# A change to a kernel

A Trainium2 kernel in raw Bass. Each change is traced through the code before it is run; then its result is given, and at the end why.

## The inputs

From the reference program:

~~~python
kernel_name = 'mk_seq_postln_d1_jaxref_r8_02c4b4'
_drawn_inputs = setup_inputs
def setup_inputs(seed: int=0):
    np.random.seed(seed)
    _w = jnp.asarray
    def _L0_attn_setup():
        import jax, jax.numpy as jnp
        import numpy as np
        DIM = 128
        HEADS = 16
        DIM_HEAD = DIM // HEADS
        LATENT = DIM // 4
        SCALE = DIM_HEAD ** (-0.5)
        key = jax.random.key(seed)
        ks = jax.random.split(key, 8)
        B, S = (2, 256)
        init = lambda k, shape, fan_in: jax.random.normal(k, shape, jnp.float32) * fan_in ** (-0.5)
        return {'x': jax.random.normal(ks[0], (B, S, DIM), jnp.float32), 'Wq': init(ks[1], (DIM, DIM), DIM), 'bq': jnp.zeros((DIM,), jnp.float32), 'Wl': init(ks[2], (DIM, LATENT), DIM), 'bl': jnp.zeros((LATENT,), jnp.float32), 'Wk': init(ks[3], (LATENT, DIM), LATENT), 'bk': jnp.zeros((DIM,), jnp.float32), 'Wv': init(ks[4], (LATENT, DIM), LATENT), 'bv': jnp.zeros((DIM,), jnp.float32), 'Wo': init(ks[5], (DIM, DIM), DIM), 'bo': jnp.zeros((DIM,), jnp.float32)}
    _L0_attn_in = _L0_attn_setup()
    def _L0_ffn_setup():
        import jax, jax.numpy as jnp
        import numpy as np
        B, L, H, E, FF, C = (4, 256, 128, 8, 512, 2)
        key = jax.random.key(seed)
        ks = jax.random.split(key, 6)
        s = 0.02
        return {'x': jax.random.normal(ks[0], (B, L, H), dtype=jnp.float32), 'Wg': jax.random.normal(ks[1], (H, E), dtype=jnp.float32) * s, 'W1': jax.random.normal(ks[2], (E, H, FF), dtype=jnp.float32) * s, 'b1': jnp.zeros((E, FF), dtype=jnp.float32), 'W2': jax.random.normal(ks[3], (E, FF, H), dtype=jnp.float32) * s, 'b2': jnp.zeros((E, H), dtype=jnp.float32)}
    _L0_ffn_in = _L0_ffn_setup()
    _d = {'L0_attn_x': _L0_attn_in['x'], 'L0_attn_Wq': _L0_attn_in['Wq'], 'L0_attn_bq': _L0_attn_in['bq'], 'L0_attn_Wl': _L0_attn_in['Wl'], 'L0_attn_bl': _L0_attn_in['bl'], 'L0_attn_Wk': _L0_attn_in['Wk'], 'L0_attn_bk': _L0_attn_in['bk'], 'L0_attn_Wv': _L0_attn_in['Wv'], 'L0_attn_bv': _L0_attn_in['bv'], 'L0_attn_Wo': _L0_attn_in['Wo'], 'L0_attn_bo': _L0_attn_in['bo'], 'L0_ffn_Wg': _L0_ffn_in['Wg'], 'L0_ffn_W1': _L0_ffn_in['W1'], 'L0_ffn_b1': _L0_ffn_in['b1'], 'L0_ffn_W2': _L0_ffn_in['W2'], 'L0_ffn_b2': _L0_ffn_in['b2']}
    _x0 = _d['L0_attn_x']
    _d['L0_attn_x'] = jax.random.normal(jax.random.fold_in(jax.random.key(seed), 1), (16, 256, 128), dtype=_x0.dtype)
    del _x0
    return _d
def setup_inputs(seed=0):
    import zlib
    import numpy as np
    out = dict(_drawn_inputs(seed))
    spreads = {'L0_attn_bq': (0.0, 0.436),
     'L0_attn_bl': (0.0, 0.1),
     'L0_attn_bk': (0.0, 0.8),
     'L0_attn_bv': (0.0, 0.1),
     'L0_attn_bo': (0.0, 0.1),
     'L0_ffn_b1': (0.0, 0.427),
     'L0_ffn_b2': (0.0, 0.1)}
    factors = {}
    for name, (base, spread) in spreads.items():
        noise = np.random.default_rng([zlib.crc32(name.encode()), seed]).standard_normal(out[name].shape)
        drawn = base * np.exp(spread * noise) if base else spread * noise
        out[name] = jnp.asarray(drawn.astype(out[name].dtype))
    for name, factor in factors.items():
        out[name] = (out[name] * factor).astype(out[name].dtype)
    return out
~~~

## The kernel

This version passes the check below. Parts that the changes do not touch are left out, as marked.

~~~python
from contextlib import ExitStack
import concourse.bass as bass
from concourse import mybir
P = 128
ALU = mybir.AluOpType
ACT = mybir.ActivationFunctionType
AX = mybir.AxisListType.X
F32 = mybir.dt.float32
F32R = mybir.dt.float32r
BF16 = mybir.dt.bfloat16
F16 = mybir.dt.float16
I32 = mybir.dt.int32
U32 = mybir.dt.uint32
BATCHES, SEQ, D = 16, 256, 128
HEADS, DH, LATENT = 16, 8, 32
EXPERTS, FF = 8, 512
TOKENS = BATCHES * SEQ
CAPACITY = TOKENS * 2 // EXPERTS
TILES = TOKENS // P
PAIRS = BATCHES // 2
NPART = TILES * EXPERTS
SCALE = DH ** -0.5
EPS = 1e-5
NR = NG = 4
TERMS = 3
GATED = D + EXPERTS
CHUNKS = CAPACITY // P
SEARCH_STEPS = 12
FBLK = FF // P
HOT_PARTS = 8
ID_BASE = TOKENS // 2
PREP_AT = {0: "xT", 1: "q", 2: "latent", 4: "k", 12: "v"}
MAX_AT = {3: "max3", 6: "max0", 9: "max1", 13: "max2"}
TAIL_AT = {5: "norm", 8: "oT", 10: "y", 14: "xcT", 15: "logits"}
BANK = {"xT": 0, "q": 1, "latent": 0, "max3": 1, "k": 0, "norm": 1, "max0": 0, "oT": 1, "max1": 0, "y": 1, "v": 0,
        "max2": 1, "xcT": 0, "logits": 1}
READS = {"latent": "xT", "q": "xT", "k": "latent", "v": "latent", "oT": "norm", "y": "oT", "logits": "xcT"}
OFFSET, SLOT = [0, DH + 1, 2 * (DH + 1), 0], [0, 0, 0, 1]
FIRST_BANK = [k % 3 for k in range(HEADS - 1)] + [1]
FIRST_AGO = [next(a for a in range(1, 5) if FIRST_BANK[(k - a) % HEADS] == FIRST_BANK[k]) for k in range(HEADS)]
def half_jobs(prep, this, nxt, tail):
    jobs = {}
    if prep:
        jobs.update(PREP_AT)
    jobs.update({s: j for s, j in MAX_AT.items() if (this if j == "max3" else nxt)})
    if tail:
        jobs.update(TAIL_AT)
    return sorted(jobs.items())
def uses(jobs):
    return [sum(BANK[j] == bank for j in jobs) for bank in range(2)]
PROLOGUE = list(PREP_AT.values()) + ["max0", "max1", "max2"]
FIRST = [half_jobs(True, True, True, False), half_jobs(False, True, True, True)]
MIDDLE = [half_jobs(True, True, True, True), half_jobs(False, True, True, True)]
LAST = [half_jobs(False, True, True, True), half_jobs(False, True, False, True)]
N_FIRST, N_MIDDLE, N_LAST = (uses([j for h in body for _, j in h]) for body in (FIRST, MIDDLE, LAST))
BASE_FIRST = uses(PROLOGUE)
BASE_MIDDLE = [b + n for b, n in zip(BASE_FIRST, N_FIRST)]
BASE_LAST = [b + (PAIRS - 2) * n for b, n in zip(BASE_MIDDLE, N_MIDDLE)]
BASE_END = [b + n for b, n in zip(BASE_LAST, N_LAST)]
def numbers(jobs, base):
    base, out = list(base), {}
    for job in jobs:
        out[job] = base[BANK[job]]
        base[BANK[job]] = base[BANK[job]] + 1
    return out
class Half:
    def __init__(self, n, side, first=False, last=False):
        self.n, self.side, self.b = n, side, 2 * n + side
        self.prep = side == 0 and not last
        self.nxt = not (last and side == 1)
        self.prev = not (first and side == 0)
        self.ahead = not last
        body = FIRST if first else LAST if last else MIDDLE
        base = BASE_FIRST if first else BASE_LAST if last else [
            b + (n - 1) * k for b, k in zip(BASE_MIDDLE, N_MIDDLE)]
        before = uses([j for _, j in body[0]]) if side else [0, 0]
        self.side_0 = numbers([j for _, j in body[0]], base)
        self.uses = numbers([j for _, j in body[side]], [b + k for b, k in zip(base, before)])
        self.jobs = dict(body[side])
        self.after = (side + 1) % 2
        self.after_pair = n + side
def passed(engine, waits):
    engine.sem_inc(waits, 1)
def run_pairs(engine, body, last_pairs=1):
    for side in range(2):
        body(Half(0, side, first=True))
    with engine.Fori(1, PAIRS - last_pairs) as n:
        for side in range(2):
            body(Half(n, side))
    for n in range(PAIRS - last_pairs, PAIRS):
        for side in range(2):
            body(Half(n, side, last=(n == PAIRS - 1)))
def post_ln_layer(nc, x, Wq, bq, Wl, bl, Wk, bk, Wv, bv, Wo, bo, Wg, W1, b1, W2, b2, out):
    with ExitStack() as ctx:
        def sb(name, shape, dt=F32):
            return ctx.enter_context(nc.sbuf_tensor(name, shape, dt))
        def psum(name, shape):
            return ctx.enter_context(nc.psum_tensor(name, shape, F32))
        def sem(name):
            return ctx.enter_context(nc.semaphore(name))
        q_split = nc.dram_tensor("q_split", [PAIRS, NR, TERMS, DH, NG, 2, SEQ], F32, kind="Internal").ap()
        k_split = nc.dram_tensor("k_split", [PAIRS, NR, TERMS, DH, NG, 2, SEQ], F32, kind="Internal").ap()
        x1_table = nc.dram_tensor("x1_table", [TOKENS, GATED], F32, kind="Internal").ap()
        summed = nc.dram_tensor("summed", [TOKENS, D], F32, kind="Internal").ap()
        token_list = nc.dram_tensor("token_list", [EXPERTS, CAPACITY], U32, kind="Internal").ap()
# ... lines 106 to 126 left out
        rows = sb("rows", [P, TILES, GATED])
        x_pair, xT = sb("x_pair", [P, 4, D]), sb("xT", [P, 2 * SEQ])
        latT = sb("latT", [LATENT + 1, 2 * SEQ])
        kq_full = sb("kq_full", [P, 2, 2 * SEQ])
# ... lines 131 to 143 left out
        o_nat, oT = sb("o_nat", [P, 2, D]), sb("oT", [P, SEQ])
        resid, xc = sb("resid", [P, 2, D]), sb("xc", [P, 2, D])
        stats, mean_var = sb("stats", [P, 2, 6]), sb("mean_var", [P, 2, 2])
        xcT = sb("xcT", [P, SEQ])
        xc_all = sb("xc_all", [P, TILES, D])
        var_all, rstd = sb("var_all", [P, TILES]), sb("rstd", [P, TILES])
        logits = sb("logits", [P, TILES, EXPERTS])
# ... lines 151 to 154 left out
        job_full, job_free = [sem(f"job_full{i}") for i in range(2)], [sem(f"job_free{i}") for i in range(2)]
# ... lines 156 to 224 left out
        block = ctx.enter_context(nc.Block())
        def last_free(engine, job, uses_of):
            number = uses_of[job]
            if not (type(number) is int and number == 0):
                engine.wait_ge(job_free[BANK[job]], number)
        def made(engine, job, uses_of):
            engine.wait_ge(job_full[BANK[job]], uses_of[job] + 1)
        def copied_out(engine, job, uses_of):
            engine.wait_ge(job_free[BANK[job]], uses_of[job] + 1)
        x_tiled = x.rearrange("b (s p) d -> p (b s) d", p=P)
        summed_rows = summed.rearrange("(p t) d -> p t d", p=P)
        out_rows = out.rearrange("b s d -> (b s) d").rearrange("(p t) d -> p t d", p=P)
        N_WEIGHTS, N_LATE = 8, 5
        QT = TILES // 4
        @block.sync
        def _(sp):
# ... lines 241 to 253 left out
            def store_split(pair):
                for cut, parts, dram in ((q_cut, (q_hi, q_hi, q_lo), q_split), (k_cut, (k_hi, k_lo, k_hi), k_split)):
                    sp.wait_ge(cut, pair + 1)
                    for t, part in enumerate(parts):
                        sp.dma_start(dram[pair, :, t].rearrange("r d g s i -> r (d g s i)"),
                                     part[:].bitcast(F32)).then_inc(split_stored, 16)
            def load_k(pair, side):
                for r in range(NR):
                    sp.dma_start(k_first[32 * r + DH:32 * r + 32, side].rearrange("p g i -> p (g i)").bitcast(F32),
                                 k_split[pair, r, :, :, :, side].rearrange("t d g i -> (t d) g i")
                                 ).then_inc(k_first_in[side], 16)
            def load_x(pair):
                sp.dma_start(x_pair[:], x_tiled[:, bass.ds(4 * pair, 4)]).then_inc(x_pair_in, 16)
            def load_q(pair, side, r):
                sp.dma_start(q_stack[32 * r + DH:32 * r + 32, side, r].rearrange("p g i -> p (g i)").bitcast(F32),
                             q_split[pair, r, :, :, :, side].rearrange("t d g i -> (t d) g i")).then_inc(q_in[r], 16)
            def load_shift(job, uses_of, side):
                r = int(job[3])
                copied_out(sp, job, uses_of)
                sp.dma_start(q_stack[32 * r:32 * r + 1, side, r].rearrange("p g i -> p (g i)").bitcast(F32),
                             shift_t[:, r, :].bitcast(F32)).then_inc(shift_in[r], 16)
            STORES = 16 * 2 * TERMS
            sp.wait_ge(consts_set, 6)
            store_split(0)
            in_prologue = numbers(PROLOGUE, [0, 0])
            copied_out(sp, "xT", in_prologue)
            load_x(1)
            sp.wait_ge(split_stored, STORES)
            for side in range(2):
                load_k(0, side)
                for r in range(NR):
                    if side:
                        sp.wait_ge(q_in[r], 16)
                    load_q(0, side, r)
            for r in range(3):
                load_shift(f"max{r}", in_prologue, 0)
            def half(h):
                load_shift("max3", h.uses, h.side)
                if h.prep:
                    store_split(h.n + 1)
                if h.nxt:
                    load_shift("max0", h.uses, h.after)
                if h.side and (type(h.n) is not int or h.n < PAIRS - 2):
                    copied_out(sp, "xT", h.side_0)
                    load_x(h.n + 2)
                if h.ahead:
                    if h.prep:
                        sp.wait_ge(split_stored, STORES * (h.n + 2))
                    sp.wait_ge(first_full, 16 * (h.b + 1))
                    sp.wait_ge(k_kept, h.b + 1)
                    load_k(h.n + 1, h.side)
                for r in range(NR):
                    if h.ahead:
                        sp.wait_ge(second_full, 16 * h.b + 4 * r + 4)
                        load_q(h.n + 1, h.side, r)
                    if r < 2 and h.nxt:
                        load_shift(f"max{r + 1}", h.uses, h.after)
            def load_expert(e, side):
                sp.dma_start(w1_buf[:, side], W1[e]).then_inc(w_in[side], 16)
                sp.dma_start(w2_buf[:, side], W2[e].rearrange("(c f) h -> f c h", f=P)).then_inc(w_in[side], 16)
            for side in range(2):
                load_expert(side, side)
            run_pairs(sp, half, last_pairs=2)
            sp.wait_ge(rows_scaled, TILES)
            sp.dma_start(summed.rearrange("(t p) d -> p t d", p=P), rows[:, :, 0:D]).then_inc(sum_out, 16)
            sp.wait_ge(gates_made, 1)
            sp.dma_start(x1_table.rearrange("(t p) d -> p t d", p=P), rows[:]).then_inc(table_out, 16)
            sp.wait_ge(found, 1)
            sp.dma_start(token_list.rearrange("(q e) (a b) -> (e a) q b", q=2, b=32), picked[:]).then_inc(list_out, 16)
            sp.wait_ge(list_out, 16)
            sp.dma_start(index[:], token_list.rearrange("e (p c) -> p e c", c=CHUNKS)).then_inc(index_in, 16)
            with sp.Fori(1, EXPERTS // 2) as n:
                for side in range(2):
                    sp.wait_ge(down_full, 4 * (n - 1) + 2 * (side + 1))
# ... lines 328 to 337 left out
        def _(pool):
            g = nc.gpsimd
            g.memset(ident[:], 0.0).then_inc(hi_done, 1)
            pool.wait_ge(hi_done, 1)
            g.affine_select(out=ident[:], in_=ident[:], compare_op=ALU.not_equal, fill=1.0, base=0,
                            pattern=[[-1, P]], channel_multiplier=1).then_inc(consts_set, 1)
            g.memset(ones[:], 1.0).then_inc(consts_set, 1)
# ... lines 345 to 353 left out
            def split(uses_of):
                for job, full, hi, lo_, done in (("q", q_full, q_hi, q_lo, q_cut), ("k", k_full, k_hi, k_lo, k_cut)):
                    copied_out(pool, job, uses_of)
                    passed(pool, pool_waits)
                    g.tensor_tensor(lo_[:], full, hi[:].bitcast(F32), ALU.subtract).then_inc(done, 1)
            def copy_v(batch, side):
                passed(pool, pool_waits)
                src = v_stage[:, 2 * side:2 * side + 2].rearrange("p j (h d) -> p j h d", h=HEADS)
                for r in range(NR):
                    heads = slice(NG * r, NG * r + NG)
                    g.tensor_copy(v_ones[:, side, :, heads, OFFSET[r]:OFFSET[r] + DH], src[:, :, heads]).then_inc(v_ready, 1)
            def keep_centred(batch):
                pool.wait_ge(centred, 2 * batch + 2)
                passed(pool, pool_waits)
                g.tensor_copy(xc_all[:, bass.ds(2 * batch, 2)], xc[:]).then_inc(xc_kept, 1)
            g.iota(part_i[:], pattern=[[0, 2]], base=0, channel_multiplier=1).then_inc(indices_set, 1)
            g.iota(col_i[:, 0], pattern=[[0, 16], [1, EXPERTS]], base=0, channel_multiplier=0).then_inc(indices_set, 1)
            g.iota(col_i[:, 1], pattern=[[1, 16], [0, EXPERTS]], base=0, channel_multiplier=0).then_inc(indices_set, 1)
            g.iota(iota32_i[:], pattern=[[1, 32]], base=0, channel_multiplier=0).then_inc(indices_set, 1)
            g.iota(token_i[:], pattern=[[P, TILES]], base=-ID_BASE, channel_multiplier=1).then_inc(indices_set, 1)
            g.memset(ones_b[:], 1.0).then_inc(indices_set, 1)
            pool.wait_ge(indices_set, 6)
# ... lines 376 to 383 left out
            g.tensor_tensor(rows[:, :, 0:D], rows[:, :, 0:D], bo_all[:].unsqueeze(1).to_broadcast([P, TILES, D]),
                            ALU.add).then_inc(rows_biased, 1)
            def half(h):
                if h.side == 0:
                    if h.prev:
                        pool.wait_ge(pv_done, 4 * h.b)
                    copy_v(h.b + 1, 1)
                    if h.prep:
                        split(h.uses)
                elif h.ahead:
                    pool.wait_ge(pv_done, 4 * h.b)
                    copied_out(pool, "v", h.side_0)
                    copy_v(h.b + 1, 0)
                if h.prev:
                    keep_centred(h.b - 1)
# ... lines 399 to 408 left out
            def gather(n, side, again):
# ... lines 410 to 417 left out
                for c in range(CHUNKS):
                    g.indirect_dma_start(taken[:, side, c], None, x1_table,
                                         bass.IndirectOffsetOnAxis(ap=from_index[:, side, c:c + 1], axis=0)
                                         ).then_inc(taken_in[2 * side + c // 4], 16)
            def scatter(n, side, first=False):
                e = 2 * n + side
                if not (type(n) is int and n == 0):
                    pool.wait_ge(added[side], 16 * CHUNKS * n)
                    passed(pool, pool_waits)
                g.tensor_copy(to_index[:, side], index[:, bass.ds(e, 1)].rearrange("p o c -> p (o c)")).then_inc(to_set, 1)
                pool.wait_ge(to_set, e + 1)
                if not first:
                    before = 16 * CHUNKS * (n if side == 0 else n + 1)
                    pool.wait_ge(added[1 - side], before)
                for c in range(CHUNKS):
                    pool.wait_ge(y_made, 8 * e + c + 1)
                    passed(pool, pool_waits)
                    g.indirect_dma_start(summed, bass.IndirectOffsetOnAxis(ap=to_index[:, side, c:c + 1], axis=0),
                                         y_out[:, side, c], None, compute_op=ALU.add).then_inc(added[side], 16)
            gather(0, 0, False)
            gather(0, 1, False)
            for side in range(2):
                gather(1, side, True)
                scatter(0, side, first=(side == 0))
            with pool.Fori(2, EXPERTS // 2) as n:
                for side in range(2):
                    gather(n, side, True)
                    scatter(n - 1, side)
            for side in range(2):
                scatter(EXPERTS // 2 - 1, side)
        @block.scalar
        def _(act):
            s = nc.scalar
            act.wait_ge(weights_in, 16 * N_WEIGHTS)
            act.dma_start(rows[:, :, 0:D], x_tiled).then_inc(rows_in, 16)
            def evacuate(job, uses_of):
                if job not in ("xT", "latent", "k", "q", "v", "oT", "xcT"):
                    return
                made(act, job, uses_of)
                bank = ps_job[:, BANK[job]]
                if job == "xT":
                    ins = s.copy(xT[:], bank)
                elif job == "latent":
                    ins = s.activation(latT[0:LATENT], bank[0:LATENT], ACT.Identity, bias=bl_col[:, 0:1])
                elif job in ("k", "q"):
                    full, hi, col = (k_full, k_hi, bk_col) if job == "k" else (q_full, q_hi, bq_col)
                    s.activation(hi[:], bank, ACT.Identity, bias=col[:, 0:1])
                    ins = s.activation(full, bank, ACT.Identity, bias=col[:, 0:1])
                elif job == "v":
                    ins = s.copy(v_stage[:].rearrange("p a b -> p (a b)"), bank)
                elif job == "oT":
                    ins = s.copy(oT[:], bank[:, 0:SEQ])
                else:
                    ins = s.copy(xcT[:], bank[:, 0:SEQ])
                ins.then_inc(job_free[BANK[job]], 1)
            def keep_k(pair, side):
                act.wait_ge(k_first_in[side], 64 * (pair + 1))
                s.activation(k_second[:, side], k_first[:, side], ACT.Identity,
                             bias=shift_rows[:, 0:1]).then_inc(k_kept, 1)
# ... lines 477 to 479 left out
            act.wait_ge(shift_ones, 1 + NR)
            in_prologue = numbers(PROLOGUE, [0, 0])
            for job in PROLOGUE:
                evacuate(job, in_prologue)
            keep_k(0, 0)
            def half(h):
                for k in range(HEADS):
                    r, gg = divmod(k, NG)
                    head = 16 * h.b + k
                    if k in h.jobs:
                        job = h.jobs[k]
                        if job in ("k", "q"):
                            act.wait_ge(k_cut if job == "k" else q_cut, h.n + 1)
                            act.wait_ge(split_stored, 16 * 2 * TERMS * (h.n + 1))
                        if job == "v":
                            act.wait_ge(v_ready, NR * (h.b + 2))
                        evacuate(job, h.uses)
                    act.wait_ge(second_full, head + 1)
                    if gg == 0 and (h.prev or r >= 2):
                        act.wait_ge(pv_done, 4 * h.b + r - 1)
                    s.activation(probs[:, 4 * (r % 2) + gg], ps_second[:, k % 2], ACT.Exp,
                                 scale=SCALE).then_inc(exp_done, 1)
                    if k == 5 and h.nxt:
                        keep_k(h.after_pair, h.after)
                    if k == 15:
                        act.wait_ge(pv_done, 4 * h.b + 3)
                        if h.prev:
                            made(act, "norm", h.uses)
                        s.copy(oT_raw[:, 0], ps_pv[:, 0]).then_inc(o_copied, 1)
# ... lines 509 to 523 left out
            def gelu(n, blk):
                for f in range(FBLK):
                    act.wait_ge(up_full, 16 * n + 4 * blk + f + 1)
                    if f == 0 and not (type(n) is int and blk < 2):
                        act.wait_ge(down_full, 4 * n + blk - 1)
                    passed(act, act_waits)
                    s.activation(hT[:, blk % 2, f], ps_up[:, f], ACT.Gelu,
                                 bias=b1_cols[:, bass.ds(FBLK * (2 * n + blk // 2) + f, 1)]).then_inc(gelu_done, 1)
            for blk in range(4):
                gelu(0, blk)
            with act.Fori(1, EXPERTS // 2) as n:
                for blk in range(4):
                    gelu(n, blk)
            def normalise(q):
                act.wait_ge(f_biased, q + 1)
                for t in range(QT * q, QT * (q + 1)):
                    s.activation(xc_all[:, t], xc_all[:, t], ACT.Identity, scale=f_rstd[:, t:t + 1],
                                 bias=f_bias[:, t:t + 1]).then_inc(f_done, 1)
# ... lines 542 to 549 left out
        def _(pe):
# ... lines 551 to 554 left out
            pe.wait_ge(latent_one, 1)
            for i in range(2):
                mm = t_.matmul(ps_pv[:, 0, i:i + 1], bias_perm[:, i], ones[0:1, 0:1], start=True, stop=True)
            mm.then_inc(bias_made, 1)
            def run_job(job, uses_of, batch, tail_batch=None):
                last_free(pe, job, uses_of)
                if job in READS:
                    copied_out(pe, READS[job], uses_of)
                bank = ps_job[:, BANK[job]]
                if job == "xT":
                    pe.wait_ge(x_pair_in, 16 * (batch + 1))
                    for c in range(4):
                        mm = t_.transpose(bank[:, c * P:(c + 1) * P], x_pair[:, c], ident[:])
                elif job == "latent":
                    mm = t_.matmul(bank[0:LATENT, :], wl[:], xT[:], start=True, stop=True)
                elif job == "k":
                    mm = t_.matmul(bank, wk[:], latT[0:LATENT], start=True, stop=True)
                elif job == "q":
                    mm = t_.matmul(bank, wq[:], xT[:], start=True, stop=True)
                elif job == "v":
                    for c in range(4):
                        o = bank[:, c * D:(c + 1) * D]
                        mm = t_.matmul(o, latT[:, c * P:(c + 1) * P], wv[:], start=True, stop=True)
                elif job.startswith("max"):
                    r = int(job[3])
                    pe.wait_ge(first_free, 16 * batch + 4 * (r + 1))
                    mm = t_.transpose(bank[0:2 * NG, 0:P], row_max[:, r], ident[:])
                elif job == "norm":
                    pe.wait_ge(o_copied, 2 * tail_batch + 2)
                    for i in range(2):
                        for slot_ in range(2):
                            mm = t_.transpose(bank[:, (2 * i + slot_) * P:(2 * i + slot_ + 1) * P],
                                              oT_raw[:, slot_, i * P:(i + 1) * P], ident[:])
                elif job == "oT":
                    for i in range(2):
                        mm = t_.transpose(bank[:, i * P:(i + 1) * P], o_nat[:, i], ident[:])
                elif job == "y":
                    for i in range(2):
                        o = bank[:, i * D:(i + 1) * D]
                        mm = t_.matmul(o, oT[:, i * P:(i + 1) * P], wo[:], start=True, stop=True)
                elif job == "xcT":
                    pe.wait_ge(centred, 2 * tail_batch + 2)
                    for i in range(2):
                        mm = t_.transpose(bank[:, i * P:(i + 1) * P], xc[:, i], ident[:])
                else:
                    for i in range(2):
                        mm = t_.matmul(bank[:, i * EXPERTS:(i + 1) * EXPERTS], xcT[:, i * P:(i + 1) * P], wg[:],
                                       start=True, stop=True)
                mm.then_inc(job_full[BANK[job]], 1)
            def first_pass(batch, side, pair, k, fresh):
                r, gg = divmod(k, NG)
                if k == 0:
                    pe.wait_ge(k_first_in[side], 64 * (pair + 1))
                if gg == 0:
                    pe.wait_ge(q_in[r], 16 * (batch + 1))
                if not (fresh and k < 3):
                    pe.wait_ge(first_free, 16 * batch + k - FIRST_AGO[k] + 1)
                for i in range(2):
# ... lines 613 to 616 left out
            def pv(batch, side, r):
                for j in range(2):
                    for gg in range(NG):
                        mm = t_.matmul(ps_pv[32 * gg:32 * gg + 32, SLOT[r]], v_ones[:, side, j, NR * r + gg],
                                       probs[:, 4 * (r % 2) + gg, j * SEQ:(j + 1) * SEQ],
                                       start=(j == 0 and r in (0, 3)), stop=(j == 1 and r in (2, 3)),
                                       tile_position=(0, 32 * gg), skip_group_check=True)
                mm.then_inc(pv_done, 1)
            in_prologue = numbers(PROLOGUE, [0, 0])
            for job in PREP_AT.values():
                run_job(job, in_prologue, 0)
            pe.wait_ge(bias_out, 1)
            for k in range(HEADS):
                if k in MAX_AT and MAX_AT[k] != "max3":
                    run_job(MAX_AT[k], in_prologue, 0)
                first_pass(0, 0, 0, k, True)
            def half(h):
                for k in range(HEADS):
                    r, gg = divmod(k, NG)
                    if k in h.jobs:
                        job = h.jobs[k]
                        if job == "xT":
                            run_job(job, h.uses, h.n + 1)
                        elif job == "max3":
                            run_job(job, h.uses, h.b)
                        else:
                            run_job(job, h.uses, h.b + 1, h.b - 1)
                    if h.nxt:
                        first_pass(h.b + 1, h.after, h.after_pair, k, False)
                    if k == 0:
                        pe.wait_ge(k_kept, h.b + 1)
                    if gg == 0:
                        pe.wait_ge(shift_in[r], 16 * (h.b + 1))
                    if h.prev or k >= 2:
                        pe.wait_ge(exp_done, 16 * h.b + k - 1)
                    for j in range(2):
                        mm = t_.matmul(ps_second[:, k % 2, j * SEQ:(j + 1) * SEQ],
                                       k_second[:, h.side, gg, j * P:(j + 1) * P],
                                       q_stack[:, h.side, r, gg], start=True, stop=True)
                    mm.then_inc(second_full, 1)
                    if k == 2 and h.prev:
                        pe.wait_ge(exp_done, 16 * h.b)
                        pe.wait_ge(o_copied, 2 * h.b - 1)
                        pv(h.b - 1, 1 - h.side, 3)
                    if k in (6, 10, 14):
                        group = k // 4 - 1
                        pe.wait_ge(exp_done, 16 * h.b + 4 * (group + 1))
                        if group == 0:
                            pe.wait_ge(v_ready, NR * (h.b + 1))
                            if h.prev:
                                pe.wait_ge(o_copied, 2 * h.b)
                        pv(h.b, h.side, group)
            run_pairs(pe, half)
            pe.wait_ge(exp_done, 16 * BATCHES)
            pe.wait_ge(o_copied, 2 * BATCHES - 1)
            pv(BATCHES - 1, 1, 3)
            at_end = numbers(TAIL_AT.values(), BASE_END)
            for job in TAIL_AT.values():
                run_job(job, at_end, None, BATCHES - 1)
            dv = [0]
            def dve_step(n=1):
                dv[0] += n
                pe.wait_ge(dve_a, dv[0])
# ... lines 680 to 723 left out
            mm.then_inc(pe_a, 1)
            def turn(n, blk):
                side, hb = divmod(blk, 2)
                pe.wait_ge(taken_in[blk], 64 * (n + 1))
                if not (type(n) is int and n == 0 and blk == 0):
                    pe.wait_ge(turned_copied, 4 * n + blk)
                for c in range(4):
                    mm = t_.transpose(ps_turn[:, c * P:(c + 1) * P], taken[:, side, 4 * hb + c, 0:D], ident[:])
                mm.then_inc(turned, 1)
            def up(n, blk, fs):
                side = blk // 2
                if fs[0] == 0:
                    if blk % 2 == 0:
                        pe.wait_ge(w_in[side], 32 * (n + 1))
                    pe.wait_ge(turned_copied, 4 * n + blk + 1)
                for f in fs:
                    if not (type(n) is int and n == 0 and blk == 0):
                        pe.wait_ge(gelu_done, 16 * n + 4 * blk + f - 3)
                    t_.matmul(ps_up[:, f], w1_buf[:, side, f * P:(f + 1) * P], takenT[:, blk % 2],
                              start=True, stop=True).then_inc(up_full, 1)
            def down(n, blk, early):
                side = blk // 2
                pe.wait_ge(gelu_done, 16 * n + 4 * blk + 4)
                if not early:
                    pe.wait_ge(y_summed, 4 * n + blk - 1)
                for c in range(4):
                    for f in range(FBLK):
                        mm = t_.matmul(ps_second[:, blk % 2, c * P:(c + 1) * P], hT[:, blk % 2, f, c * P:(c + 1) * P],
                                       w2_buf[:, side, f], start=(f == 0), stop=(f == FBLK - 1))
                mm.then_inc(down_full, 1)
            pe.wait_ge(found, 1)
            def four_blocks(n, begin):
                turn(n, 0)
                if not begin:
                    down(n - 1, 3, False)
                up(n, 0, (0, 1))
                for blk in range(1, 4):
                    turn(n, blk)
                    up(n, blk - 1, (2, 3))
                    up(n, blk, (0,))
                    down(n, blk - 1, begin and blk < 3)
                    up(n, blk, (1,))
                up(n, 3, (2, 3))
            four_blocks(0, True)
            with pe.Fori(1, EXPERTS // 2) as n:
                four_blocks(n, False)
            down(EXPERTS // 2 - 1, 3, False)
        @block.vector
        def _(dve):
# ... lines 773 to 784 left out
            v.tensor_copy(bq_col[:], ps_pv[:, 0, 0:1])
            v.tensor_copy(bk_col[:], ps_pv[:, 0, 1:2]).then_inc(bias_out, 1)
            def take_maxima(batch, k):
                r, gg = divmod(k, NG)
                dve.wait_ge(first_full, 16 * batch + k + 1)
                v.tensor_reduce(row_max[:, r, 2 * gg:2 * gg + 2],
                                ps_first[:, FIRST_BANK[k]].rearrange("p (i j) -> p i j", i=2),
                                AX, ALU.max).then_inc(first_free, 1)
            def evacuate(job, uses_of, batch, tail):
                if job in ("xT", "latent", "k", "q", "v", "oT", "xcT"):
                    return
                made(dve, job, uses_of)
                bank = ps_job[:, BANK[job]]
                if job.startswith("max"):
                    r = int(job[3])
                    if not (type(batch) is int and batch == 0):
                        dve.wait_ge(shift_in[r], 16 * batch)
                    ins = v.tensor_scalar(shift_t[:, r], bank[0:2 * NG, 0:P], -1.0, None, ALU.mult)
                elif job == "norm":
                    raw = bank.rearrange("p (i s g c) -> p i s g c", i=2, s=2, g=NG)
                    dens = den[:].rearrange("p i (r g) -> p i g r", g=NG)
                    end = OFFSET[2] + DH + 1
                    v.reciprocal(dens[:, :, :, 0:3], raw[:, :, 0, :, DH:end:DH + 1]).then_inc(den_done, 1)
                    v.reciprocal(dens[:, :, :, 3:4], raw[:, :, 1, :, DH:DH + 1]).then_inc(den_done, 1)
                    dve.wait_ge(den_done, 2 * tail + 2)
                    for i in range(2):
                        v.tensor_tensor(o_nat[:, i].rearrange("p (r g d) -> p g r d", r=NR, g=NG)[:, :, 0:3],
                                        raw[:, i, 0, :, 0:end].rearrange("p g (r c) -> p g r c", r=3)[:, :, :, 0:DH],
                                        dens[:, i, :, 0:3].unsqueeze(3).to_broadcast([P, NG, 3, DH]),
                                        ALU.mult).then_inc(o_scaled, 1)
                    ins = v.tensor_tensor(o_nat[:, :, 3 * NG * DH:].rearrange("p i (g d) -> p i g d", g=NG),
                                          raw[:, :, 1, :, 0:DH],
                                          den[:, :, 3 * NG:].unsqueeze(3).to_broadcast([P, 2, NG, DH]), ALU.mult)
                elif job == "y":
                    if not (type(tail) is int and tail == 0):
                        dve.wait_ge(centred, 2 * tail)
                    else:
                        dve.wait_ge(rows_biased, 1)
                    ins = v.tensor_tensor(resid[:], bank[:, 0:2 * D].rearrange("p (i d) -> p i d", i=2),
                                          rows[:, bass.ds(2 * tail, 2), 0:D], ALU.add)
                else:
                    ins = v.tensor_copy(logits[:, bass.ds(2 * tail, 2)],
                                        bank[:, 0:2 * EXPERTS].rearrange("p (i e) -> p i e", i=2))
                ins.then_inc(job_free[BANK[job]], 1)
            def finish(stage, uses_of, tail):
                if stage == 0:
                    copied_out(dve, "y", uses_of)
                    for i in range(2):
                        v.bn_stats(stats[:, i], resid[:, i]).then_inc(stats_done, 1)
                elif stage == 1:
                    dve.wait_ge(stats_done, 2 * tail + 2)
                    passed(dve, dve_waits)
                    for i in range(2):
                        v.bn_aggr(mean_var[:, i], stats[:, i]).then_inc(mv_done, 1)
                else:
                    dve.wait_ge(mv_done, 2 * tail + 2)
                    if not (type(tail) is int and tail == 0):
                        dve.wait_ge(xc_kept, tail)
                    for i in range(2):
                        v.tensor_scalar(xc[:, i], resid[:, i], mean_var[:, i, 0:1], None,
                                        ALU.subtract).then_inc(centred, 1)
                    v.tensor_copy(var_all[:, bass.ds(2 * tail, 2)].unsqueeze(2), mean_var[:, :, 1:2]).then_inc(var_kept, 1)
            sent, chained = [0], [0]
            def for_pe(ins):
                sent[0] += 1
                ins.then_inc(dve_a, 1)
                dve.wait_ge(dve_a, sent[0])
            def link(ins):
                chained[0] += 1
                ins.then_inc(own, 1)
                dve.wait_ge(own, chained[0])
# ... lines 856 to 866 left out
            link(v.scalar_tensor_tensor(out=before_b[:], in0=col_i[:, 1], scalar=part_f[:, 1:2], in1=same_e[:],
                                        op0=ALU.is_gt, op1=ALU.mult))
            in_prologue = numbers(PROLOGUE, [0, 0])
            for k in range(HEADS):
                if k in MAX_AT and MAX_AT[k] != "max3":
                    evacuate(MAX_AT[k], in_prologue, 0, 0)
                take_maxima(0, k)
            def half(h):
                for k in range(HEADS):
                    if k in h.jobs:
                        job = h.jobs[k]
                        evacuate(job, h.uses, h.b if job == "max3" else h.b + 1, h.b - 1)
                    if h.nxt:
                        take_maxima(h.b + 1, k)
                    if k in (10, 11, 12) and h.prev:
                        finish(k - 10, h.uses, h.b - 1)
                    if k == 3 and h.prev:
                        dve.wait_ge(pv_done, 4 * h.b)
                        v.tensor_copy(oT_raw[:, 1], ps_pv[:, 1]).then_inc(o_copied, 1)
            run_pairs(dve, half)
            dve.wait_ge(pv_done, 4 * BATCHES)
            v.tensor_copy(oT_raw[:, 1], ps_pv[:, 1]).then_inc(o_copied, 1)
            at_end = numbers(TAIL_AT.values(), BASE_END)
            for job in TAIL_AT.values():
                evacuate(job, at_end, None, BATCHES - 1)
                if job == "y":
                    for stage in range(3):
                        finish(stage, at_end, BATCHES - 1)
            read = [0]
            def from_pe():
                read[0] += 1
                dve.wait_ge(pe_a, read[0])
            dve.wait_ge(var_rooted, 1)
            v.reciprocal(rstd[:], rstd[:]).then_inc(rstd_made, 1)
            dve.wait_ge(rstd_made, 1)
            v.tensor_tensor(lg[:], logits[:], rstd[:].unsqueeze(2).to_broadcast([P, TILES, EXPERTS]),
                            ALU.mult).then_inc(lg_made, 1)
            dve.wait_ge(lg_made, 1)
# ... lines 905 to 908 left out
            link(v.tensor_copy(lgT[:], ps_a[:, 0:2 * P]))
            for_pe(v.tensor_reduce(abs_col[:], lgT[:], AX, ALU.max, apply_absolute_value=True))
            from_pe()
            link(v.tensor_reduce(abs_row[:], ps_pv[0:1, 0, 0:P], AX, ALU.max))
            link(v.tensor_scalar(bound[:].bitcast(I32), abs_row[:].bitcast(I32), 0x7F800000, None, ALU.bitwise_and))
            for_pe(v.tensor_scalar(bound[:], bound[:], 2.0, 1e-30, ALU.mult, ALU.max))
            from_pe()
            link(v.tensor_copy(bound_col[:], ps_a[:, 0:1]))
# ... lines 917 to 970 left out
            def scales(q):
                part = slice(QT * q, QT * (q + 1))
                dve.wait_ge(f_rooted, q + 1)
                v.reciprocal(f_rstd[:, part], f_sd[:, part]).then_inc(f_inverted, 1)
                dve.wait_ge(f_inverted, q + 1)
                v.scalar_tensor_tensor(out=f_bias[:, part].unsqueeze(2), in0=f_mv[:, part, 0:1], scalar=-1.0,
                                       in1=f_rstd[:, part].unsqueeze(2), op0=ALU.mult, op1=ALU.mult).then_inc(f_biased, 1)
            def copy_turned(n, blk):
                dve.wait_ge(turned, 4 * n + blk + 1)
                v.tensor_copy(takenT[:, blk % 2], ps_turn).then_inc(turned_copied, 1)
                if blk % 2:
                    side = blk // 2
                    e = 2 * n + side
                    if not (type(n) is int and n == 0):
                        dve.wait_ge(y_made, 8 * (e - 2) + 8)
                    v.tensor_copy(gates[:, side].unsqueeze(2), taken[:, side, :, bass.ds(D + e, 1)]).then_inc(gates_kept, 1)
# ... lines 987 to 1023 left out
_INS = ['L0_attn_x', 'L0_attn_Wq', 'L0_attn_bq', 'L0_attn_Wl', 'L0_attn_bl', 'L0_attn_Wk', 'L0_attn_bk',
        'L0_attn_Wv', 'L0_attn_bv', 'L0_attn_Wo', 'L0_attn_bo', 'L0_ffn_Wg', 'L0_ffn_W1', 'L0_ffn_b1',
        'L0_ffn_W2', 'L0_ffn_b2']
def kernel(**inputs):
# ... lines 1028 to 1033 left out
    for name in _INS:
        a = _np.ascontiguousarray(inputs[name])
        arrays[f"in_{name}"] = a
        args.append(nc.dram_tensor(f"in_{name}", a.shape, _mybir.dt.from_np(a.dtype), kind="ExternalInput").ap())
    out = nc.dram_tensor("out", (BATCHES, SEQ, D), F32, kind="ExternalOutput").ap()
# ... lines 1039 to 1041 left out
~~~

## The check

Each version is built for the chip and then run in the instruction-level simulator with its race detector on. The run must end, and the outputs must be finite and agree with the reference within bounds. A version can fail by a data race, a semaphore race, a deadlock, NaN or inf, wrong values, a read of memory that it has not written, or a refusal by the build. The simulator fills memory that was never written with NaN and refuses most reads of bytes that still belong to an earlier tile.

## Change 1, to the kernel above

~~~diff
--- before.py
+++ after.py
@@ -29,33 +29,39 @@
 FBLK = FF // P
 HOT_PARTS = 8
 ID_BASE = TOKENS // 2
-PREP_AT = {0: "xT", 1: "q", 2: "latent", 4: "k", 12: "v"}
-MAX_AT = {3: "max3", 6: "max0", 9: "max1", 13: "max2"}
-TAIL_AT = {5: "norm", 8: "oT", 10: "y", 14: "xcT", 15: "logits"}
-BANK = {"xT": 0, "q": 1, "latent": 0, "max3": 1, "k": 0, "norm": 1, "max0": 0, "oT": 1, "max1": 0, "y": 1, "v": 0,
-        "max2": 1, "xcT": 0, "logits": 1}
-READS = {"latent": "xT", "q": "xT", "k": "latent", "v": "latent", "oT": "norm", "y": "oT", "logits": "xcT"}
+PREP_AT = {0: "latent", 1: "q", 2: "k", 11: "v"}
+TURN_AT = {12: "xT"}
+MAX_AT = {3: "max3", 6: "max0", 10: "max1", 13: "max2"}
+TAIL_AT = {5: "norm", 7: "oT", 9: "y", 14: "xcT", 15: "logits"}
+BANK = {"first_xT": 0, "latent": 0, "q": 1, "k": 0, "max3": 1, "norm": 1, "max0": 0, "oT": 1, "y": 1, "max1": 0,
+        "v": 1, "xT": 1, "max2": 0, "xcT": 1, "logits": 0}
+READS = {"k": "latent", "v": "latent", "oT": "norm", "y": "oT", "logits": "xcT"}
 OFFSET, SLOT = [0, DH + 1, 2 * (DH + 1), 0], [0, 0, 0, 1]
 FIRST_BANK = [k % 3 for k in range(HEADS - 1)] + [1]
 FIRST_AGO = [next(a for a in range(1, 5) if FIRST_BANK[(k - a) % HEADS] == FIRST_BANK[k]) for k in range(HEADS)]
-def half_jobs(prep, this, nxt, tail):
+def half_jobs(prep, turn, nxt, tail):
     jobs = {}
     if prep:
         jobs.update(PREP_AT)
-    jobs.update({s: j for s, j in MAX_AT.items() if (this if j == "max3" else nxt)})
+    if turn:
+        jobs.update(TURN_AT)
+    jobs.update({s: j for s, j in MAX_AT.items() if nxt or j == "max3"})
     if tail:
         jobs.update(TAIL_AT)
     return sorted(jobs.items())
 def uses(jobs):
     return [sum(BANK[j] == bank for j in jobs) for bank in range(2)]
-PROLOGUE = list(PREP_AT.values()) + ["max0", "max1", "max2"]
-FIRST = [half_jobs(True, True, True, False), half_jobs(False, True, True, True)]
-MIDDLE = [half_jobs(True, True, True, True), half_jobs(False, True, True, True)]
-LAST = [half_jobs(False, True, True, True), half_jobs(False, True, False, True)]
-N_FIRST, N_MIDDLE, N_LAST = (uses([j for h in body for _, j in h]) for body in (FIRST, MIDDLE, LAST))
+PROLOGUE = ["first_xT", "latent", "q", "k", "v", "xT", "max0", "max1", "max2"]
+FIRST = [half_jobs(True, False, True, False), half_jobs(False, True, True, True)]
+MIDDLE = [half_jobs(True, False, True, True), half_jobs(False, True, True, True)]
+LAST_BUT_ONE = [half_jobs(True, False, True, True), half_jobs(False, False, True, True)]
+LAST = [half_jobs(False, False, True, True), half_jobs(False, False, False, True)]
+N_FIRST, N_MIDDLE, N_LAST_BUT_ONE, N_LAST = (
+    uses([j for h in body for _, j in h]) for body in (FIRST, MIDDLE, LAST_BUT_ONE, LAST))
 BASE_FIRST = uses(PROLOGUE)
 BASE_MIDDLE = [b + n for b, n in zip(BASE_FIRST, N_FIRST)]
-BASE_LAST = [b + (PAIRS - 2) * n for b, n in zip(BASE_MIDDLE, N_MIDDLE)]
+BASE_LAST_BUT_ONE = [b + (PAIRS - 3) * n for b, n in zip(BASE_MIDDLE, N_MIDDLE)]
+BASE_LAST = [b + n for b, n in zip(BASE_LAST_BUT_ONE, N_LAST_BUT_ONE)]
 BASE_END = [b + n for b, n in zip(BASE_LAST, N_LAST)]
 def numbers(jobs, base):
     base, out = list(base), {}
@@ -64,14 +70,16 @@
         base[BANK[job]] = base[BANK[job]] + 1
     return out
 class Half:
-    def __init__(self, n, side, first=False, last=False):
+    def __init__(self, n, side):
+        first, last_but_one, last = (type(n) is int and n == k for k in (0, PAIRS - 2, PAIRS - 1))
         self.n, self.side, self.b = n, side, 2 * n + side
         self.prep = side == 0 and not last
         self.nxt = not (last and side == 1)
         self.prev = not (first and side == 0)
         self.ahead = not last
-        body = FIRST if first else LAST if last else MIDDLE
-        base = BASE_FIRST if first else BASE_LAST if last else [
+        self.turn = side == 0 and not (last_but_one or last)
+        body = FIRST if first else LAST_BUT_ONE if last_but_one else LAST if last else MIDDLE
+        base = BASE_FIRST if first else BASE_LAST_BUT_ONE if last_but_one else BASE_LAST if last else [
             b + (n - 1) * k for b, k in zip(BASE_MIDDLE, N_MIDDLE)]
         before = uses([j for _, j in body[0]]) if side else [0, 0]
         self.side_0 = numbers([j for _, j in body[0]], base)
@@ -81,15 +89,15 @@
         self.after_pair = n + side
 def passed(engine, waits):
     engine.sem_inc(waits, 1)
-def run_pairs(engine, body, last_pairs=1):
+def run_pairs(engine, body):
     for side in range(2):
-        body(Half(0, side, first=True))
-    with engine.Fori(1, PAIRS - last_pairs) as n:
+        body(Half(0, side))
+    with engine.Fori(1, PAIRS - 2) as n:
         for side in range(2):
             body(Half(n, side))
-    for n in range(PAIRS - last_pairs, PAIRS):
+    for n in (PAIRS - 2, PAIRS - 1):
         for side in range(2):
-            body(Half(n, side, last=(n == PAIRS - 1)))
+            body(Half(n, side))
 def post_ln_layer(nc, x, Wq, bq, Wl, bl, Wk, bk, Wv, bv, Wo, bo, Wg, W1, b1, W2, b2, out):
     with ExitStack() as ctx:
         def sb(name, shape, dt=F32):
@@ -276,7 +284,7 @@
             sp.wait_ge(consts_set, 6)
             store_split(0)
             in_prologue = numbers(PROLOGUE, [0, 0])
-            copied_out(sp, "xT", in_prologue)
+            copied_out(sp, "first_xT", in_prologue)
             load_x(1)
             sp.wait_ge(split_stored, STORES)
             for side in range(2):
@@ -288,32 +296,29 @@
             for r in range(3):
                 load_shift(f"max{r}", in_prologue, 0)
             def half(h):
-                load_shift("max3", h.uses, h.side)
                 if h.prep:
                     store_split(h.n + 1)
-                if h.nxt:
-                    load_shift("max0", h.uses, h.after)
-                if h.side and (type(h.n) is not int or h.n < PAIRS - 2):
-                    copied_out(sp, "xT", h.side_0)
-                    load_x(h.n + 2)
+                load_shift("max3", h.uses, h.side)
                 if h.ahead:
                     if h.prep:
                         sp.wait_ge(split_stored, STORES * (h.n + 2))
                     sp.wait_ge(first_full, 16 * (h.b + 1))
                     sp.wait_ge(k_kept, h.b + 1)
                     load_k(h.n + 1, h.side)
+                if h.turn:
+                    load_x(h.n + 2)
                 for r in range(NR):
                     if h.ahead:
                         sp.wait_ge(second_full, 16 * h.b + 4 * r + 4)
                         load_q(h.n + 1, h.side, r)
-                    if r < 2 and h.nxt:
-                        load_shift(f"max{r + 1}", h.uses, h.after)
+                    if r < 3 and h.nxt:
+                        load_shift(f"max{r}", h.uses, h.after)
             def load_expert(e, side):
                 sp.dma_start(w1_buf[:, side], W1[e]).then_inc(w_in[side], 16)
                 sp.dma_start(w2_buf[:, side], W2[e].rearrange("(c f) h -> f c h", f=P)).then_inc(w_in[side], 16)
             for side in range(2):
                 load_expert(side, side)
-            run_pairs(sp, half, last_pairs=2)
+            run_pairs(sp, half)
             sp.wait_ge(rows_scaled, TILES)
             sp.dma_start(summed.rearrange("(t p) d -> p t d", p=P), rows[:, :, 0:D]).then_inc(sum_out, 16)
             sp.wait_ge(gates_made, 1)
@@ -451,11 +456,11 @@
             act.wait_ge(weights_in, 16 * N_WEIGHTS)
             act.dma_start(rows[:, :, 0:D], x_tiled).then_inc(rows_in, 16)
             def evacuate(job, uses_of):
-                if job not in ("xT", "latent", "k", "q", "v", "oT", "xcT"):
+                if job not in ("first_xT", "xT", "latent", "k", "q", "v", "oT", "xcT"):
                     return
                 made(act, job, uses_of)
                 bank = ps_job[:, BANK[job]]
-                if job == "xT":
+                if job in ("first_xT", "xT"):
                     ins = s.copy(xT[:], bank)
                 elif job == "latent":
                     ins = s.activation(latT[0:LATENT], bank[0:LATENT], ACT.Identity, bias=bl_col[:, 0:1])
@@ -561,7 +566,7 @@
                 if job in READS:
                     copied_out(pe, READS[job], uses_of)
                 bank = ps_job[:, BANK[job]]
-                if job == "xT":
+                if job in ("first_xT", "xT"):
                     pe.wait_ge(x_pair_in, 16 * (batch + 1))
                     for c in range(4):
                         mm = t_.transpose(bank[:, c * P:(c + 1) * P], x_pair[:, c], ident[:])
@@ -623,8 +628,8 @@
                                        tile_position=(0, 32 * gg), skip_group_check=True)
                 mm.then_inc(pv_done, 1)
             in_prologue = numbers(PROLOGUE, [0, 0])
-            for job in PREP_AT.values():
-                run_job(job, in_prologue, 0)
+            for job in PROLOGUE[:6]:
+                run_job(job, in_prologue, 1 if job == "xT" else 0)
             pe.wait_ge(bias_out, 1)
             for k in range(HEADS):
                 if k in MAX_AT and MAX_AT[k] != "max3":
@@ -636,7 +641,7 @@
                     if k in h.jobs:
                         job = h.jobs[k]
                         if job == "xT":
-                            run_job(job, h.uses, h.n + 1)
+                            run_job(job, h.uses, h.n + 2)
                         elif job == "max3":
                             run_job(job, h.uses, h.b)
                         else:
@@ -654,7 +659,7 @@
                                        k_second[:, h.side, gg, j * P:(j + 1) * P],
                                        q_stack[:, h.side, r, gg], start=True, stop=True)
                     mm.then_inc(second_full, 1)
-                    if k == 2 and h.prev:
+                    if k == 1 and h.prev:
                         pe.wait_ge(exp_done, 16 * h.b)
                         pe.wait_ge(o_copied, 2 * h.b - 1)
                         pv(h.b - 1, 1 - h.side, 3)
@@ -791,7 +796,7 @@
                                 ps_first[:, FIRST_BANK[k]].rearrange("p (i j) -> p i j", i=2),
                                 AX, ALU.max).then_inc(first_free, 1)
             def evacuate(job, uses_of, batch, tail):
-                if job in ("xT", "latent", "k", "q", "v", "oT", "xcT"):
+                if job in ("first_xT", "xT", "latent", "k", "q", "v", "oT", "xcT"):
                     return
                 made(dve, job, uses_of)
                 bank = ps_job[:, BANK[job]]
@@ -878,9 +883,9 @@
                         evacuate(job, h.uses, h.b if job == "max3" else h.b + 1, h.b - 1)
                     if h.nxt:
                         take_maxima(h.b + 1, k)
-                    if k in (10, 11, 12) and h.prev:
-                        finish(k - 10, h.uses, h.b - 1)
-                    if k == 3 and h.prev:
+                    if k in (9, 10, 11) and h.prev:
+                        finish(k - 9, h.uses, h.b - 1)
+                    if k == 2 and h.prev:
                         dve.wait_ge(pv_done, 4 * h.b)
                         v.tensor_copy(oT_raw[:, 1], ps_pv[:, 1]).then_inc(o_copied, 1)
             run_pairs(dve, half)
~~~

### Trace

1. Hunks in order.
- Tables: the side-0 jobs become latent@0, q@1, k@2, v@11. xT moves to step 12 of side 1. max1 moves to 10, oT to 7, y to 9. Banks change: v, xT, xcT go to 1; max2 and logits to 0. READS drops latent→xT and q→xT.
- PROLOGUE becomes first_xT, latent, q, k, v, xT, max0..2, and LAST_BUT_ONE bodies and bases are added.
- Half and run_pairs: the last two pairs are unrolled on every engine.
- sync: copied_out on first_xT; store_split now precedes max3; load_x moves to side 0; max0 to max2 shifts follow load_q.
- ACT, PE, DVE: the name first_xT is added; PE's xT uses n+2; the prologue runs xT for pair 1.
- PE: pv of group 3 moves from k=2 to k=1. DVE: slot-1 copy moves from k=3 to k=2, and finish to 9, 10, 11.

2. Prologue counts. Bank 0: first_xT=0, latent=1, k=2, max0=3, max1=4, max2=5. Bank 1: q=0, v=1, xT=2. BASE_FIRST=[6,3]. Does latent wait for first_xT's copy without READS? `last_free` waits job_free[0]>=1, which is that copy. q is number 0 on bank 1 and has no wait, but PE already passed the wait before latent. k waits job_free[0]>=2, and v waits job_free[0]>=2 and job_free[1]>=1. The prologue's own reads of the first xT are ordered.

3. xT overwrite in the prologue. ACT's `s.copy(xT[:], bank)` for the second xT waits job_full[1]>=3. That increment is on the last transpose, after latent and q matmuls in PE order, and PE matmuls complete in order. The write cannot overtake the old readers.

4. Who orders the new xT contents before their first reader? Half(0,0) runs latent at k=0: `t_.matmul(bank[0:LATENT, :], wl[:], xT[:], ...)`. Its waits: latent is number 6 on bank 0, so job_free[0]>=6. READS has no latent entry. ACT's xT copy increments job_free[1] to 3. The bank-0 count to 6 consists of ACT's first_xT, latent, k and DVE's max0, max1, max2. ACT's k copy precedes its v and xT copies, so it says nothing about xT.

5. Is there an indirect path? After the xT transposes PE waits on:
- bias_out, a DVE increment;
- k_first_in[0]>=64 and q_in[r]>=16, which sync issues after q_cut, k_cut, split_stored and first_xT's copy; these rest on ACT's q and k evacuations, both earlier than xT's;
- first_free, from DVE's take_maxima, which waits only first_full;
- job_free[0]>=3, 4, 5 for max0..2, from ACT's k copy and then DVE.
DVE's max jobs at batch 0 skip `shift_in`. None passes through ACT after its v copy, and that v copy is what xT's transposes waited for (job_free[1]>=2). The first wait that follows the xT copy is q at k=1, number 3 on bank 1, job_free[1]>=3; next is `pe.wait_ge(k_kept, h.b + 1)` at k=0, placed after run_job. Both come after latent. Part of first_pass is left out; its printed waits do not include xT's copy, and the unseen lines are not guessed at. PE's read of xT and ACT's write of xT are unordered by anything printed.

6. Is this also so for later pairs? Half(n,1): xT at 12 on bank 1, xcT at 14 on bank 1. xcT's `last_free` requires xT copied out, so latent of the next pair is covered from pair 1 on. The prologue has no xcT or any bank-1 job after xT, so only half(0,0) is open.

7. x_pair reuse. Half(0,0) does load_x(2) after max3's copied_out. max3 follows q on bank 1: q=3, max3=4, so job_free[1]>=5, past the prologue's xT=2. The transposes of x_pair are finished. Half(0,1) xT waits x_pair_in>=16*3, three loads. Middle n: load_x(n+2) and wait 16(n+3), equal. PAIRS-2 and PAIRS-1 load nothing and turn nothing.

8. Bases. The Fori covers n=1..5, five trips = PAIRS-3; n=6 uses BASE_LAST_BUT_ONE, n=7 BASE_LAST. The side-1 body of n=6 has no xT, as LAST_BUT_ONE says. The counts agree.

9. pv(3) at k=1 of half b: waits exp_done>=16b and o_copied>=2b-1. ACT's last exp of b-1 needs only second_full 16b, already issued, and its k=15 copy needs pv_done 4(b-1)+3, met in the previous half. At k=1 the head before waits exp_done>=16b. No cycle. DVE at k=2 waits pv_done>=4b, then norm at 5 waits o_copied>=2b: met.

10. Sync order. store_split(n+1) waits q_cut and k_cut from Pool, which waits pv_done>=4b (PE k=1) and the q and k copies (k=1, 2). PE first needs shift_in[3] at k=12, and max3 at k=3 depends on nothing from sync but shift_in of the previous batch. The max0..2 shifts are issued after second_full 4, 8, 12 of this half, and are needed in the next half. No hang appears.

11. Tail chain: norm@5, oT@7, y@9, finish stages at 9 to 11, xcT@14 waiting centred>=2·tail+2. finish(0) at 9 follows evacuation of y at the same step. v@11 waits y's bank. v_ready>=4(2n+2) is reached by Pool's copy_v early in side 0. latT's overwrite at k=0 follows v's matmuls in PE order. All close.

12. Weighing. No hang or bad count was found. The one fault is the missing order between ACT's prologue copy of pair 1's xT and PE's first latent in half(0,0). In time the copy probably lands long before, so values would be right, but the race detector is expected to report unordered accesses to xT. Forecast: a data race on xT.

Verdict before the run: it fails with a data race (chance of passing: 8 in 100).

### Result

The version failed with a data race.

~~~text
RaceCondition: Single-core race (core 0)
READ(xT) without proper synchronization with prior op WRITE(xT) which is Activation instruction #10, but this READ is only synchronized with Activation instructions through #9.
Prior Instruction I-1189 : ACT TensorCopy wait:S[job_full1]>=3 out=[dt.float32@xT_set:[[512, 128], [1, 512]]] in=[dt.float32@banks_set+2048:[[4096, 128], [1, 512]]]  update:S[job_free1]++1
Current Instruction I-2107 :  PE Matmult wait:S[job_free0]>=6 out=[dt.float32@banks_set+1536:[[4096, 32], [1, 512]]] in=[dt.float32@xT_set:[[512, 128], [1, 512]], dt.float32@wl_set:[[32, 128], [1, 32]]] start_tensor_calc=True stop_tensor_calc=True tile_size=(128, 32) tile_position=(0, 0)  update:S[job_full0]++1
~~~

## Trying a fix

Steps 4 and 5 found this fault: I-1189 is ACT's prologue copy of pair 1's xT, raising job_free1 to 3. I-2107 is PE's first latent matmul in half(0,0), whose job_free0>=6 misses that copy. One PE wait after the prologue jobs supplies it.

~~~diff
--- before.py
+++ after.py
@@ -631,4 +631,5 @@
             for job in PROLOGUE[:6]:
                 run_job(job, in_prologue, 1 if job == "xT" else 0)
+            copied_out(pe, "xT", in_prologue)
             pe.wait_ge(bias_out, 1)
             for k in range(HEADS):
~~~

PE now waits for job_free[1]>=3, the xT copy's own increment, before latent and q. Bank 1's next job is issued after that wait, so the count is unambiguous. ACT's copy needs only earlier prologue jobs and load_x(1), so no printed cycle appears. Later pairs are covered by xcT's last_free. The remaining risk is a second race behind this one, in the moved steps or left-out lines. Chance of passing: 88 in 100.

The patched version passed the check.

The pass confirms that the wait orders ACT's copy before half(0,0)'s "latent", and the feared second race did not show; the patched version was not run on a chip. It is a cure that keeps every moved job. PE now waits before the whole prologue first pass, giving up a possible overlap with that copy. The same wait could stand directly before "latent" in half(0,0).

## Why change 1 failed

In a kernel ordered by counts like this one, a reader on another engine than the writer needs a wait on a count that implies the write; a count on another bank does not serve unless it is itself ordered after that write. This rule comes from the code and the message. Before the change, the READS entry and the bank shared by "xT" and "latent" each supplied the order.

On a chip. The Trainium skill's "Trainium Architecture — The Big Picture" calls engines independent and unsynchronised access a real hazard, so a chip has no order either; stale data would be read only if ACT lagged past the whole first pass, which is not run.

The trace in hindsight. Steps 4 and 5 decided it, and step 5 names the exact pair; step 6 rightly limits the fault to the first pair, since xcT's `last_free` covers later ones.

Step 5, "The first wait that follows the xT copy is q at k=1": false. `k_kept`>=1 at k=0 comes earlier, because `keep_k(0, 0)` follows ACT's prologue copies; it still stands after "latent".

Step 9, "the head before waits exp_done>=16b", holds for head k=1, issued just before that `pv`; head k=0 waits 16b-1.

Step 10, "depends on nothing from sync but shift_in of the previous batch": false on side 0. There the bank-1 count that "max3" waits for includes q's copy, before which ACT waits `split_stored`; sync issued those stores before that half, so no hang follows.

Step 5 left first_pass's unseen lines open; the message settles that nothing there gave an order. The patched version's pass found no further fault in the simulator.

To carry over. When a job is moved to another bank or into a prologue, or a reader's entry for it in a read-dependency table is removed, check at its first reader that the remaining wait counts imply the writer's copy, for the first trip separately from the steady loop.
